# A change to a kernel

A Trainium2 kernel in raw Bass. Each change is traced through the code before it is run; then its result is given, and at the end why.

## The inputs

From the reference program:

~~~python
kernel_name = 'mk_decoder_postln_d2_seqx_r8_98fb0b'
~~~

The reference program's inputs, by name, type and shape:

~~~text
x: float32 [8, 128, 512]
ctx_4096: float32 [8, 128, 512]
mask_1x1xSxS2_ff0: float32 [1, 1, 128, 128]
L0_attn_w_down: float32 [128, 512]
L0_attn_b_down: float32 [128]
L0_attn_w_up: float32 [512, 128]
L0_attn_b_up: float32 [512]
L0_attn_gate1: float32 []
L0_attn_hy_in_w: float32 [552, 128]
L0_attn_hy_conv_w: float32 [288, 1, 7]
L0_attn_hy_conv_b: float32 [288]
L0_attn_hy_dt_bias: float32 [4]
L0_attn_hy_A_log: float32 [4]
L0_attn_hy_D: float32 [4]
L0_attn_hy_fcD_w: float32 [4, 256]
L0_attn_hy_norm_w: float32 [256]
L0_attn_hy_out_w: float32 [128, 256]
L0_xattn_Wq: float32 [1536, 512]
L0_xattn_Wk: float32 [384, 512]
L0_xattn_Wv: float32 [384, 512]
L0_xattn_Wo: float32 [512, 1536]
L0_ffn_gate_w: int32 [512, 1792]
L0_ffn_gate_z: int32 [4, 1792]
L0_ffn_gate_s: float32 [4, 1792]
L0_ffn_up_w: int32 [512, 1792]
L0_ffn_up_z: int32 [4, 1792]
L0_ffn_up_s: float32 [4, 1792]
L0_ffn_down_w: int32 [1792, 512]
L0_ffn_down_z: int32 [14, 512]
L0_ffn_down_s: float32 [14, 512]
L1_attn_w_qkv: float32 [1536, 512]
L1_attn_b_qkv: float32 [1536]
L1_attn_w_out: float32 [512, 512]
L1_attn_b_out: float32 [512]
L1_xattn_Wq: float32 [4096, 512]
L1_xattn_Wk: float32 [1024, 512]
L1_xattn_Wv: float32 [1024, 512]
L1_xattn_Wo: float32 [512, 4096]
L1_xattn_q_norm_w: float32 [128]
L1_xattn_k_norm_w: float32 [128]
L1_ffn_W: float32 [512, 512]
L1_ffn_b: float32 [512]
L1_ffn_A: float32 [8, 16, 512]
L1_ffn_B: float32 [8, 512, 16]
L1_ffn_router_W: float32 [8, 512]
L1_ffn_router_b: float32 [8]
~~~

## The kernel

This version passes the check below. Parts that the changes do not touch are left out, as marked.

~~~python
import math
from contextlib import ExitStack
import numpy as np
import concourse.bass as bass
from concourse import mybir
from concourse.alu_op_type import AluOpType as ALU
FP32 = mybir.dt.float32
F32R = mybir.dt.float32r
INT32 = mybir.dt.int32
ACT = mybir.ActivationFunctionType
AX = mybir.AxisListType.X
P = 128
B, S, D = 8, 128, 512
KC = D // P
TOK = B * S
HALF = 512
# ... lines 17 to 19 left out
def raw(ap):
    return ap.bitcast(FP32)
class Memory:
    def __init__(self, sb):
        self.xtok = sb("xtok", [P, B, D])
        self.xT_hi = sb("xT_hi", [P, KC, TOK], F32R)
        self.xT_lo = sb("xT_lo", [P, KC, TOK], F32R)
        self.cT_hi = sb("cT_hi", [P, KC, TOK], F32R)
        self.cT_lo = sb("cT_lo", [P, KC, TOK], F32R)
        self.ident, self.ones = sb("ident", [P, P]), sb("ones", [P, P])
# ... lines 30 to 32 left out
        self.norm_bank = None
class Chain:
# ... lines 35 to 40 left out
    def end(self):
        assert self.n == self.per, (self.n, self.per)
def three(pe, out, a_hi, a_lo, b_hi, b_lo, first, last):
    pe.matmul(out, a_hi, b_hi, start=first, stop=False)
    pe.matmul(out, a_lo, b_hi, start=False, stop=False)
    return pe.matmul(out, a_hi, b_lo, start=False, stop=last)
# ... lines 47 to 49 left out
def norm_vector(dve, m, s, transposed=True):
    for b in range(B):
        dve.bn_stats(m.stats[:, b, :], m.xtok[:, b, :]).then_inc(s["stats"], 1)
    dve.wait_ge(s["stats"], B)
    for b in range(B):
        dve.bn_aggr(m.meanvar[:, b, :], m.stats[:, b, :]).then_inc(s["aggr"], 1)
    dve.wait_ge(s["aggr"], B)
    dve.tensor_scalar(m.var[:, :], m.meanvar[:, :, 1], LN_EPS, None, ALU.add).then_inc(s["var"], 1)
    dve.wait_ge(s["rstd"], 1)
    for b in range(B + 2):
        if b < B:
            dve.tensor_scalar(m.xtok[:, b, :], m.xtok[:, b, :], m.meanvar[:, b, 0:1], m.rstd[:, b:b + 1],
                              ALU.subtract, ALU.mult).then_inc(s["x"], 1)
        if transposed and b >= 2:
            t = b - 2
            dve.wait_ge(s["hi"], t + 1)
            dve.tensor_tensor(m.xT_lo[:, :, t * P:(t + 1) * P], m.norm_bank[t % 2][:, :].rearrange("p (c n) -> p c n", c=KC),
                              raw(m.xT_hi[:, :, t * P:(t + 1) * P]), ALU.subtract).then_inc(s["lo"], 1)
def norm_gpsimd(pool, m, s):
    pool.wait_ge(s["var"], 1)
    pool.tensor_tensor(m.rstd[:, :], m.var[:, :], m.minus_half[:, 0:B], ALU.pow).then_inc(s["rstd"], 1)
def norm_tensor(pe, m, s):
    for b in range(B):
        pe.wait_ge(s["x"], b + 1)
        if b >= 2:
            pe.wait_ge(s["lo"], b - 1)
        for c in range(KC):
            last = pe.transpose(m.norm_bank[b % 2][:, c * P:(c + 1) * P], m.xtok[:, b, c * P:(c + 1) * P], m.ident[:, :])
        last.then_inc(s["turned"], 1)
def norm_scalar(act, m, s):
    for b in range(B):
        act.wait_ge(s["turned"], b + 1)
        act.activation(m.xT_hi[:, :, b * P:(b + 1) * P], m.norm_bank[b % 2][:, :].rearrange("p (c n) -> p c n", c=KC),
                       ACT.Copy).then_inc(s["hi"], 1)
# ... lines 84 to 91 left out
def hydra_stage(nc, m, io, sem):
    with ExitStack() as ctx:
        def sb(name, shape, dt=FP32):
            return ctx.enter_context(nc.sbuf_tensor("hy_" + name, shape, dt))
        def pb(name, n=HALF):
            return ctx.enter_context(nc.psum_tensor("hy_" + name, [P, n], FP32))
# ... lines 98 to 113 left out
        gate = sb("gate", [P, 1])
# ... lines 115 to 122 left out
        sp = [sb(f"sp{i}", [P, L * 2 * NH]) for i in range(6)]
# ... lines 124 to 137 left out
        bank = [pb(f"bank{i}") for i in range(6)]
# ... lines 139 to 145 left out
        with nc.Block() as block:
            @block.sync
            def _(sp_):
# ... lines 149 to 167 left out
            def _(pool):
# ... lines 169 to 197 left out
            def _(pe):
# ... lines 199 to 264 left out
            def _(act):
# ... lines 266 to 275 left out
                with act.Fori(0, LAYERS) as i:
# ... lines 277 to 295 left out
                    for t in range(L):
                        act.wait_ge(s["y_tr"], L * i + t + 1)
                        for c in range(2):
                            act.activation(yT[:, c, t * P:(t + 1) * P], bank[2 + t % 2][:, c * P:(c + 1) * P], ACT.Copy,
                                           scale=norm_w[:, c:c + 1]).then_inc(s["y_T"], 1)
# ... lines 301 to 304 left out
            def _(dve):
# ... lines 306 to 309 left out
                pre = Chain(dve, s["alpha"])
# ... lines 311 to 317 left out
                with dve.Fori(0, LAYERS) as i:
# ... lines 319 to 371 left out
                    for t in range(L + 1):
# ... lines 373 to 379 left out
                        if t:
                            dve.wait_ge(s["y_mm"], L * i + t)
                            dve.tensor_tensor(yz[:, t - 1, :], bank[(t - 1) % 2][:, 0:DIN], z_act[:, t - 1, :], ALU.mult).then_inc(s["yz"], 1)
# ... lines 383 to 387 left out
                dve.wait_ge(ld["up"], 48)
                dve.scalar_tensor_tensor(m.xtok[:, :, :], m.xtok[:, :, :], 2.0, bc(b_up[:, :], 1, [P, B, D]), ALU.mult, ALU.add).then_inc(s["xres"], 1)
                for h in range(2):
                    cols = slice(h * HALF, (h + 1) * HALF)
                    dve.wait_ge(s["u"], 2 * LAYERS + h + 1)
                    pre.step(dve.tensor_scalar(x_mid[:, cols], x_mid[:, cols], mix[:, 0:1], None, ALU.mult))
                    dve.scalar_tensor_tensor(hm[:, cols], uT[:, cols], mix[:, 1:2], x_mid[:, cols], ALU.mult, ALU.add).then_inc(s["mixed"], 1)
                dve.wait_ge(s["xres"], 1)
                for b in range(B):
                    dve.wait_ge(s["up_mm"], b + 1)
                    dve.tensor_tensor(m.xtok[:, b, :], m.xtok[:, b, :], bank[b % 2][:, :], ALU.add).then_inc(s["resid"], 1)
def cross0_stage(nc, m, io, sem):
    G, HD, Q = 4, 96, 4
    ROW, BLOCKS = 32, 3
    FEATS = G * HD
    KEYS = 2 * P
    UNITS = Q * B
    CTX_ITEMS = B + 2 * BLOCKS
    FILLS = UNITS
    PIECES_Q, PIECES_O = KC, BLOCKS
    STEPS = UNITS + 4
    with ExitStack() as ctx:
        def sb(name, shape, dt=FP32):
            return ctx.enter_context(nc.sbuf_tensor("xa0_" + name, shape, dt))
        def pb(name, n=HALF):
            return ctx.enter_context(nc.psum_tensor("xa0_" + name, [P, n], FP32))
        SLOT = KC * FEATS
        raw_k, raw_v = (m.pre[:, n * SLOT:(n + 1) * SLOT].rearrange("p (c n) -> p c n", c=KC) for n in range(2))
        raw_q = raw_k
        raw_o = m.pre[:, SLOT:2 * SLOT].rearrange("p (j n) -> p j n", j=BLOCKS)
        wide_hi, wide_lo = (sb(n, [P, 2, SLOT], F32R) for n in ("wide_hi", "wide_lo"))
        k_hi, k_lo, v_hi, v_lo = (w[:, n, :].rearrange("p (c n) -> p c n", c=KC) for n in range(2) for w in (wide_hi, wide_lo))
        q0_hi, q0_lo = (sb(n, [P, SLOT], F32R) for n in ("q_hi", "q_lo"))
        spare_hi, spare_lo = (x[:, 0:3, :].rearrange("p c n -> p (c n)") for x in (m.cT_hi, m.cT_lo))
        out_hi, out_lo = (x[:, 2 * TOK:2 * TOK + 2 * BLOCKS * P].rearrange("p (a n) -> p a n", a=2) for x in (spare_hi, spare_lo))
        kT = sb("kT", [P, BLOCKS, B, KEYS])
        v = sb("v", [P, B, 2, FEATS])
        qT = sb("qT", [P, 2, BLOCKS, 2 * P])
        prob = sb("prob", [P, 3, Q, KEYS])
        prT = sb("prT", [P, 2 * Q, P])
        peak, total, inv = (sb(n, [P, 3, Q]) for n in ("peak", "total", "inv"))
        score = pb("score", 4 * HALF)
        score4 = score[:, :].rearrange("p (r n) -> p r n", r=4)
        turn = pb("turn", 2 * HALF)
# ... lines 432 to 438 stand in the diff
        def wq(i):
            hi, lo = (q0_hi, q0_lo) if i % 2 == 0 else (spare_hi, spare_lo)
            return [w[:, 0:SLOT].rearrange("p (c n) -> p c n", c=KC) for w in (hi, lo)]
        def wo(i):
            return [w[:, 1 - i % 2, :].rearrange("p (j n) -> p j n", j=BLOCKS) for w in (wide_hi, wide_lo)]
        def mixed(w, c):
            return w[:, c, :].rearrange("p (g j f) -> p j g f", g=G, j=BLOCKS)
        def blocks(w, c):
            return w[:, c, :].rearrange("p (j g f) -> p j g f", g=G, j=BLOCKS)
# ... lines 448 to 451 left out
        with nc.Block() as block_:
            @block_.sync
            def _(sp):
                src = io["wq0"].rearrange("(c p) (g i n) -> p c g i n", p=P, g=G, i=Q)
                out = io["wo0"].rearrange("(g i j f) n -> f g i j n", g=G, i=Q, j=BLOCKS)
                for i in range(Q):
                    if i == 0:
                        sp.wait_ge(s["k_lo"], KC)
                    else:
                        sp.wait_ge(s["split_q"], PIECES_Q * i)
                    for g in range(G):
                        sp.dma_start(raw_q[:, :, g * HD:(g + 1) * HD], src[:, :, g, i, :]).then_inc(s["ld_q"], 16)
                    if i == 0:
                        sp.wait_ge(s["v_lo"], 1)
                    else:
# ... lines 467 to 472 stand in the diff
                    one = m.ones[:, 0:1].unsqueeze(2).unsqueeze(2).to_broadcast(list(src.shape)) if len(src.shape) == 4 else \
                        bc(m.ones[:, 0:1], 2, [P, 1, src.shape[2]])
                    pool.tensor_tensor(hi, src, one, ALU.mult).then_inc(s["hi"], 1)
                    pool.wait_ge(s["hi"], n)
                    pool.tensor_tensor(lo, src, raw(hi), ALU.subtract).then_inc(done, 1)
                def split_q(i, c):
                    if c == 0:
                        pool.wait_ge(s["ld_q"], 16 * G * (i + 1))
                        if i == 1:
                            pool.wait_ge(s["pre_mm"], CTX_ITEMS)
                        if i >= 2:
                            pool.wait_ge(s["q_mm"], B * (i - 1))
                    hi, lo = wq(i)
                    split(mixed(raw_q, c), blocks(hi, c), blocks(lo, c), s["split_q"], (PIECES_Q + PIECES_O) * i + c + 1)
                def split_o(i, j):
                    if j == 0:
                        pool.wait_ge(s["ld_o"], 16 * G * (i + 1))
                        if i < 2:
                            pool.wait_ge(s["pre_mm"], CTX_ITEMS + (B if i == 0 else B + 2 * BLOCKS))
                        else:
                            pool.wait_ge(s["rows"], B * (i - 1))
                    hi, lo = wo(i)
                    split(raw_o[:, j:j + 1, :], hi[:, j:j + 1, :], lo[:, j:j + 1, :], s["split_o"],
                          (PIECES_Q + PIECES_O) * i + PIECES_Q + j + 1)
                norm_gpsimd(pool, m, n0)
                for c in range(PIECES_Q):
                    split_q(0, c)
                for j in range(PIECES_O):
                    split_o(0, j)
                for t in range(STEPS):
                    u = t - 3
                    if UNITS - B <= u < UNITS:
                        batch_rstd(pool, m, n1, u % B)
                    if t < UNITS:
                        pool.wait_ge(s["inv"], t + 1)
                        pool.tensor_tensor(prob[:, t % 3, :, :], prob[:, t % 3, :, :], bc(inv[:, t % 3, :], 2, [P, Q, KEYS]),
# ... lines 509 to 516 left out
            def _(pe):
                def keys(out, x_hi, x_lo, j, h):
                    cols = slice(h * HALF, (h + 1) * HALF)
# ... lines 520 to 522 left out
                def values_of(out, x_hi, x_lo, b):
                    cols = slice(b * P, (b + 1) * P)
# ... lines 525 to 527 left out
                def queries(f, out):
                    p = f // 2
                    i, cols = p // 4, slice(p % 4 * 2 * P, (p % 4 + 1) * 2 * P)
                    if f % (2 * 4) == 0:
                        pe.wait_ge(s["split_q"], PIECES_Q * (i + 1))
                    hi, lo = wq(i)
# ... lines 534 to 565 left out
                def scores(u):
# ... lines 567 to 573 left out
                    for j in range(BLOCKS):
                        for r in range(G):
                            part = slice(r * ROW, (r + 1) * ROW)
# ... lines 577 to 602 left out
                def out_rows(u):
                    i = u // B
                    pe.wait_ge(s["out_lo"], u + 1)
                    pe.wait_ge(s["q"], min(u + 6, FILLS))
                    if u % B == 0:
                        pe.wait_ge(s["split_o"], PIECES_O * (i + 1))
                    if u:
                        pe.wait_ge(s["add"], u)
                    hi, lo = wo(i)
                    for j in range(BLOCKS):
                        cols = slice(j * P, (j + 1) * P)
                        last = three(pe, rows[:, :], out_hi[:, u % 2, cols], out_lo[:, u % 2, cols], hi[:, j, :], lo[:, j, :],
                                     j == 0, j == BLOCKS - 1)
                    last.then_inc(s["rows"], 1)
# ... lines 617 to 641 left out
            def _(act):
# ... lines 643 to 707 left out
            def _(dve):
                dve.wait_ge(s["v_hi"], 1)
                dve.tensor_tensor(v_lo, raw_v, raw(v_hi), ALU.subtract).then_inc(s["v_lo"], 1)
                for c in range(KC):
                    dve.wait_ge(s["k_hi"], c + 1)
                    dve.tensor_tensor(blocks(k_lo, c), mixed(raw_k, c), raw(blocks(k_hi, c)), ALU.subtract).then_inc(s["k_lo"], 1)
# ... lines 714 to 730 left out
                        dve.tensor_tensor(m.xtok[:, b, :], m.xtok[:, b, :], rows[:, :], ALU.add).then_inc(s["add"], 1)
# ... lines 732 to 748 left out
def cross1_stage(nc, m, io, sem):
    G, HD, Q = 8, 128, 4
    UNITS = G * B
    QW, KW = Q * HD, 2 * HD
    PIECES_Q, PIECES_KV, PIECES_O = 4, 2, 4
    STEPS = UNITS + 4
    with ExitStack() as ctx:
        def sb(name, shape, dt=FP32):
            return ctx.enter_context(nc.sbuf_tensor("xa1_" + name, shape, dt))
        def pb(name):
            return ctx.enter_context(nc.psum_tensor("xa1_" + name, [P, HALF], FP32))
# ... lines 760 to 767 left out
        v_hi, v_lo = (sb(n, [P, 3, HD], F32R) for n in ("v_hi", "v_lo"))
        prob = sb("prob", [P, 2, Q, S])
        pr_hi, pr_lo = (sb(n, [P, Q, S], F32R) for n in ("pr_hi", "pr_lo"))
        peak, total, inv = (sb(n, [P, 2, Q]) for n in ("peak", "total", "inv"))
        out_hi, out_lo = (sb(n, [P, 2, Q, S], F32R) for n in ("out_hi", "out_lo"))
        qp, kvp, qt, kt, score, turn, mixed, rows = (pb(n) for n in ("qp", "kvp", "qt", "kt", "score", "turn", "mixed", "rows"))
# ... lines 774 to 778 left out
        with nc.Block() as block:
            @block.sync
            def _(sp):
# ... lines 782 to 803 left out
            def _(pool):
                def split(src, hi, lo, done, n):
                    one = bc(m.ones[:, 0:1], 2, [P, src.shape[1], src.shape[2]])
                    pool.tensor_tensor(hi, src, one, ALU.mult).then_inc(s["hi"], 1)
# ... lines 808 to 816 left out
                def split_q(g, i):
# ... lines 818 to 823 left out
                def split_o(g, i):
# ... lines 825 to 856 left out
            def _(pe):
                def project_kv(u):
                    g, b = u // B, u % B
                    cols = slice(b * P, (b + 1) * P)
# ... lines 861 to 871 left out
                def project_q(u):
                    g, b = u // B, u % B
                    cols = slice(b * P, (b + 1) * P)
# ... lines 875 to 916 left out
                def out_rows(u):
                    g = u // B
                    pe.wait_ge(s["out_lo"], u + 1)
                    if u % B == 0:
                        pe.wait_ge(s["split_o"], PIECES_O * (g + 1))
                    if u:
                        pe.wait_ge(s["add"], u)
                    for h in range(Q):
                        last = three(pe, rows[:, :], out_hi[:, u % 2, h, :], out_lo[:, u % 2, h, :],
                                     o_hi[:, g % 2, h, :], o_lo[:, g % 2, h, :], h == 0, h == Q - 1)
                    last.then_inc(s["rows"], 1)
# ... lines 928 to 963 left out
            def _(act):
# ... lines 965 to 1015 left out
            def _(dve):
# ... lines 1017 to 1026 left out
                for t in range(STEPS):
                    u = t - 2
                    if 0 <= u < UNITS:
# ... lines 1030 to 1032 left out
                        dve.reciprocal(inv[:, u % 2, :], total[:, u % 2, :]).then_inc(s["inv"], 1)
                    u = t - 4
                    if 0 <= u:
# ... lines 1036 to 1039 left out
                        dve.tensor_tensor(m.xtok[:, b, :], m.xtok[:, b, :], rows[:, :], ALU.add).then_inc(s["add"], 1)
# ... lines 1041 to 1044 left out
                    if t < UNITS:
# ... lines 1046 to 1048 left out
                        dve.tensor_tensor(v_lo[:, t % 3, :], kvp[:, HD:KW], raw(v_hi[:, t % 3, :]), ALU.subtract).then_inc(s["v_lo"], 1)
                    u = t - 2
                    if 0 <= u < UNITS:
# ... lines 1052 to 1054 left out
                        dve.tensor_tensor(pr_lo[:, :, :].rearrange("p h n -> p (h n)"), turn[:, :],
                                          raw(pr_hi[:, :, :]).rearrange("p h n -> p (h n)"), ALU.subtract).then_inc(s["pr_lo"], 1)
                    if t < UNITS:
# ... lines 1058 to 1060 left out
                        dve.tensor_reduce(ssq[:, 0:Q], qn[:, :, :], AX, ALU.add).then_inc(s["ssq"], 1)
# ... lines 1062 to 1067 left out
                    if 0 <= u < UNITS:
                        dve.wait_ge(s["score"], u + 1)
                        if u >= 2:
                            dve.wait_ge(s["turn"], u - 1)
                        dve.tensor_tensor(prob[:, u % 2, :, :], score[:, :].rearrange("p (h n) -> p h n", h=Q),
                                          bc(mask[:, :], 1, [P, Q, S]), ALU.add).then_inc(s["masked"], 1)
# ... lines 1074 to 1078 left out
                    if u >= UNITS - B:
                        batch_low(dve, m, n4, u % B, kt[:, :])
                    if t < UNITS:
# ... lines 1082 to 1085 left out
                        dve.tensor_tensor(qn[:, :, :], qp[:, :].rearrange("p (h n) -> p h n", h=Q), bc(rs[:, 0:Q], 2, [P, Q, HD]),
                                          ALU.mult).then_inc(s["qn"], 1)
                        dve.tensor_scalar(kn[:, :], kvp[:, 0:HD], rs[:, Q:Q + 1], None, ALU.mult).then_inc(s["kn"], 1)
                    u = t - 2
                    if 0 <= u < UNITS:
                        dve.wait_ge(s["out_hi"], u + 1)
                        if u >= 2:
                            dve.wait_ge(s["rows"], u - 1)
                        dve.tensor_tensor(out_lo[:, u % 2, :, :].rearrange("p h n -> p (h n)"), mixed[:, :],
                                          raw(out_hi[:, u % 2, :, :]).rearrange("p h n -> p (h n)"), ALU.subtract).then_inc(s["out_lo"], 1)
INNER = 1792
# ... lines 1097 to 1256 stand in the diff
AC = AH // HC
def batch_stats(dve, m, s, b):
    dve.bn_stats(m.stats[:, b, :], m.xtok[:, b, :]).then_inc(s["stats"], 1)
    dve.wait_ge(s["stats"], b + 1)
    dve.bn_aggr(m.meanvar[:, b, :], m.stats[:, b, :]).then_inc(s["aggr"], 1)
    dve.wait_ge(s["aggr"], b + 1)
    dve.tensor_scalar(m.var[:, b:b + 1], m.meanvar[:, b, 1:2], LN_EPS, None, ALU.add).then_inc(s["var"], 1)
def batch_rstd(pool, m, s, b):
    pool.wait_ge(s["var"], b + 1)
    pool.tensor_tensor(m.rstd[:, b:b + 1], m.var[:, b:b + 1], m.minus_half[:, 0:1], ALU.pow).then_inc(s["rstd"], 1)
def batch_scale(dve, m, s, b):
    dve.wait_ge(s["rstd"], b + 1)
    dve.tensor_scalar(m.xtok[:, b, :], m.xtok[:, b, :], m.meanvar[:, b, 0:1], m.rstd[:, b:b + 1],
                      ALU.subtract, ALU.mult).then_inc(s["x"], 1)
def batch_turn(pe, m, s, b, bank):
    pe.wait_ge(s["x"], b + 1)
    for c in range(KC):
        last = pe.transpose(bank[:, c * P:(c + 1) * P], m.xtok[:, b, c * P:(c + 1) * P], m.ident[:, :])
    last.then_inc(s["turned"], 1)
def batch_high(act, m, s, b, bank):
    act.wait_ge(s["turned"], b + 1)
    act.activation(m.xT_hi[:, :, b * P:(b + 1) * P], bank.rearrange("p (c n) -> p c n", c=KC), ACT.Copy).then_inc(s["hi"], 1)
def batch_low(dve, m, s, b, bank):
    dve.wait_ge(s["hi"], b + 1)
    dve.tensor_tensor(m.xT_lo[:, :, b * P:(b + 1) * P], bank.rearrange("p (c n) -> p c n", c=KC),
                      raw(m.xT_hi[:, :, b * P:(b + 1) * P]), ALU.subtract).then_inc(s["lo"], 1)
def self_stage(nc, m, io, sem):
    UNITS = B * AC
    PAIR = 2 * P
    ROW = 32
# ... lines 1287 to 1289 left out
    with ExitStack() as ctx:
        def sb(name, shape, dt=FP32):
            return ctx.enter_context(nc.sbuf_tensor("sa_" + name, shape, dt))
        def pb(name, n=HALF):
            return ctx.enter_context(nc.psum_tensor("sa_" + name, [P, n], FP32))
# ... lines 1295 to 1313 left out
        peak, total, inv = (sb(n, [P, 3, HC]) for n in ("peak", "total", "inv"))
        score = pb("score", 4 * HALF)
        score4 = score[:, :].rearrange("p (j n) -> p j n", j=4)
        turn = pb("turn", HC * S)
# ... lines 1318 to 1323 left out
        def pair_qk(pe, p, c, q_out, k_out):
            cols = slice(p * PAIR, (p + 1) * PAIR)
# ... lines 1326 to 1348 left out
        with nc.Block() as block:
            @block.sync
            def _(sp):
                cols = io["w_qkvT"].rearrange("(c p) n -> p c n", p=P)
# ... lines 1353 to 1364 left out
            def _(pool):
# ... lines 1366 to 1369 left out
                pool.tensor_tensor(w_lo[:, :, D:2 * D], raw_k, raw(w_hi[:, :, D:2 * D]), ALU.subtract).then_inc(s["k_lo"], 1)
# ... lines 1371 to 1387 left out
            def _(pe):
# ... lines 1389 to 1422 left out
                def out_rows(b):
                    pe.wait_ge(s["oT_lo"], AC * (b + 1))
                    pe.wait_ge(s["o_lo"], 1)
                    for c in range(AC):
                        last = three(pe, proj[:, :], oT_hi[:, b % 2, c, :], oT_lo[:, b % 2, c, :], wo_hi[:, c, :], wo_lo[:, c, :],
                                     c == 0, c == AC - 1)
                    last.then_inc(s["rows"], 1)
# ... lines 1430 to 1474 left out
            def _(act):
# ... lines 1476 to 1541 left out
            def _(dve):
# ... lines 1543 to 1551 left out
                dve.tensor_copy(wv_hi[:, :, :], raw_v).then_inc(s["v_hi"], 1)
                dve.wait_ge(s["v_hi"], 1)
                dve.tensor_tensor(wv_lo[:, :, :], raw_v, raw(wv_hi[:, :, :]), ALU.subtract).then_inc(s["v_lo"], 1)
# ... lines 1555 to 1563 left out
                        dve.tensor_tensor(m.xtok[:, b, :], m.xtok[:, b, :], proj[:, :], ALU.add).then_inc(s["add"], 1)
# ... lines 1565 to 1597 left out
def lora_stage(nc, m, io, sem):
    with ExitStack() as ctx:
        def sb(name, shape, dt=FP32):
            return ctx.enter_context(nc.sbuf_tensor("lo_" + name, shape, dt))
        def pb(name):
            return ctx.enter_context(nc.psum_tensor("lo_" + name, [P, HALF], FP32))
# ... lines 1604 to 1615 left out
        low = [pb(f"low{i}") for i in range(2)]
        rows = [pb(f"rows{i}") for i in range(2)]
# ... lines 1618 to 1622 left out
        with nc.Block() as block:
            @block.sync
            def _(sp):
# ... lines 1626 to 1636 left out
            def _(pool):
                pool.wait_ge(s["ld_w"], 48)
                pool.wait_ge(s["hi"], 2)
                pool.tensor_tensor(w_lo[:, :, :], w_raw[:, :, :], raw(w_hi[:, :, :]), ALU.subtract).then_inc(s["lo"], 1)
                pool.tensor_tensor(b_lo[:, :], b_raw[:, :], raw(b_hi[:, :]), ALU.subtract).then_inc(s["lo"], 1)
                norm_gpsimd(pool, m, n5)
            @block.tensor
            def _(pe):
# ... lines 1645 to 1649 left out
                pe.wait_ge(s["lo"], 1)
                for n in range(2):
# ... lines 1652 to 1654 left out
                    last.then_inc(s["low"], 1)
                pe.wait_ge(s["wide"], 1)
                pe.matmul(small[:, 64:64 + B], wide[:, :, :].rearrange("b e r -> b (e r)"), m.ident[0:B, 0:B], start=True, stop=True).then_inc(s["route"], 1)
                pe.wait_ge(s["lo"], 2)
                for b in range(B):
# ... lines 1660 to 1665 left out
                    three(pe, rows[b % 2][:, :], t_hi[:, b, :], t_lo[:, b, :], b_hi[:, :], b_lo[:, :], False, True).then_inc(s["rows"], 1)
            @block.scalar
            def _(act):
# ... lines 1669 to 1671 left out
            def _(dve):
                ch = Chain(dve, s["chain"])
                for src, dst in ((m.xT_hi, q_hi), (m.xT_lo, q_lo)):
                    ch.step(dve.tensor_reduce(dst[:, :, :].rearrange("p c b -> p (c b)"),
                                              raw(src[:, :, :]).rearrange("p c (b s) -> p (c b) s", s=S)[:, :, Q_FIRST:Q_END], AX, ALU.add))
# ... lines 1677 to 1679 left out
                dve.tensor_copy(w_hi[:, :, :], w_raw[:, :, :]).then_inc(s["hi"], 1)
                dve.tensor_copy(b_hi[:, :], b_raw[:, :]).then_inc(s["hi"], 1)
# ... lines 1682 to 1691 left out
                dve.wait_ge(s["low"], 2)
                for n in range(2):
                    bs = slice(4 * n, 4 * n + 4)
                    ch.step(dve.tensor_tensor(t[:, bs, :], low[n][:, :].rearrange("p (b s) -> p b s", b=4), bc(route[:, bs], 2, [P, 4, S]), ALU.mult))
                dve.tensor_copy(t_hi[:, :, :], t[:, :, :]).then_inc(s["t_hi"], 1)
                dve.wait_ge(s["t_hi"], 1)
                dve.tensor_tensor(t_lo[:, :, :], t[:, :, :], raw(t_hi[:, :, :]), ALU.subtract).then_inc(s["t_lo"], 1)
                dve.tensor_tensor(m.xtok[:, :, :], m.xtok[:, :, :], bc(bias[:, :], 1, [P, B, D]), ALU.add).then_inc(s["res"], 1)
                dve.wait_ge(s["res"], 1)
                for b in range(B):
                    dve.wait_ge(s["rows"], b + 1)
                    dve.tensor_tensor(m.xtok[:, b, :], m.xtok[:, b, :], rows[b % 2][:, :], ALU.add).then_inc(s["add"], 1)
# ... lines 1704 to 1710 stand in the diff
            return ctx.enter_context(nc.sbuf_tensor(name, shape, dt))
# ... lines 1712 to 1717 stand in the diff
                early.close()
            def sem(name):
                used.append(nc.alloc_semaphore(name))
                return used[-1]
            stage(nc, m, io, sem)
            if n < len(STAGES) - 1:
                nc.clear_and_free_semaphores(used)
                nc.all_engine_barrier()
def own_features():
# ... lines 1727 to 1732 left out
def kernel(**inputs):
# ... lines 1734 to 1738 left out
    host = {
        "x": a["x"], "xT": T(a["x"].reshape(TOK, D)),
# ... lines 1741 to 1745 left out
        "ctxT": T(a["ctx_4096"].reshape(TOK, D)), "mask": a["mask_1x1xSxS2_ff0"],
        **{w.lower() + n: T(a[f"L{n}_xattn_{w}"]) for n in "01" for w in ("Wq", "Wk", "Wv", "Wo")},
        **{f"{w}_{x}": a[f"L0_ffn_{w}_{x}"] for w in ("gate", "up", "down") for x in "wzs"},
        "w_qkvT": T(a["L1_attn_w_qkv"]), "b_qkv": a["L1_attn_b_qkv"], "w_oT": T(a["L1_attn_w_out"]), "b_out": a["L1_attn_b_out"],
        "own": own_features(), "alibi": alibi_bias(),
        "f_wT": T(a["L1_ffn_W"]), "f_b": a["L1_ffn_b"], "f_aT": T(a["L1_ffn_A"].reshape(E_ * R_, D)),
        "f_bT": np.ascontiguousarray(a["L1_ffn_B"].transpose(0, 2, 1)).reshape(E_ * R_, D),
# ... lines 1753 to 1756 left out
    arrays, io = {}, {}
# ... lines 1758 to 1760 left out
        io[name] = tensor
    io["out"] = nc.dram_tensor("out", (B, S, D), FP32, kind="ExternalOutput").ap()
# ... lines 1763 to 1765 left out
~~~

## The check

Each version is built for the chip and then run in the instruction-level simulator with its race detector on. The run must end, and the outputs must be finite and agree with the reference within bounds. A version can fail by a data race, a semaphore race, a deadlock, NaN or inf, wrong values, a read of memory that it has not written, or a refusal by the build. The simulator fills memory that was never written with NaN and refuses most reads of bytes that still belong to an earlier tile. The race detector takes semaphore waits and drains, with what follows from them, as order. Queue order serves between TensorE's matmuls and transposes, except in the row-tile case below; on another engine it does not order a compute instruction's write after an earlier compute instruction's read, whatever the distance. It also counts as data races, when nothing orders them, two engines on one PSUM bank and 32-partition quadrant, reads included; two matmuls from different row tiles of one tiling mode into one bank and quadrant; and two Pool instructions in which different Q7 cores both read or both write the same 16 partitions, the cores being counted from each operand's start partition. A wait on an engine's compute instruction covers its earlier compute instructions. Most reads of SBUF or PSUM bytes last written under another tensor's name are refused, padding included.

## Change 1, to the kernel above

~~~diff
--- before.py
+++ after.py
@@ -432,7 +432,7 @@
         pv, rows = pb("pv"), pb("rows")
         m.norm_bank = [pv, rows]
         s = {n: sem("xa0_" + n) for n in (
-            "k_hi", "k_lo", "v_hi", "v_lo", "ld_q", "ld_o", "hi", "split_q", "split_o", "pre_mm", "pre_ev", "q_mm", "q",
+            "k_hi", "k_lo", "v_hi", "v_lo", "ld_q", "ld_o", "ld_next", "hi", "split_q", "split_o", "pre_mm", "pre_ev", "q_mm", "q",
             "score", "peak", "exp", "inv", "norm", "turn", "prT", "pv", "out_hi", "out_lo", "rows", "add")}
         n0 = norm_sems(sem, "n0")
         n1 = norm_sems(sem, "n1")
@@ -467,6 +467,11 @@
                         sp.wait_ge(s["split_o"], PIECES_O * i)
                     for g in range(G):
                         sp.dma_start(raw_o[g * ROW:(g + 1) * ROW, :, :], out[:, g, i, :, :]).then_inc(s["ld_o"], 16)
+                ffn_scales(sp, io, m.scales, s["ld_next"])
+                sp.wait_ge(s["split_q"], PIECES_Q * Q)
+                sp.wait_ge(s["split_o"], PIECES_O * Q)
+                ffn_stage_inputs(sp, io, *ffn_stage_buffer(m.pre), 0, s["ld_next"])
+                sp.wait_ge(s["ld_next"], 96)
             @block_.gpsimd
             def _(pool):
                 def split(src, hi, lo, done, n):
@@ -1097,160 +1102,244 @@
 MT = 2
 TURNS = INNER // (MT * P)
 WIDE = MT * P
+TILES = INNER // P
+def ffn_stage_inputs(sp, io, dest_q, dest_z, g, done):
+    cols = slice(g * WIDE, (g + 1) * WIDE)
+    for n, w in enumerate(("gate", "up")):
+        sp.dma_start(dest_q[:, :, n, :], io[w + "_w"].rearrange("(c p) n -> p c n", p=P)[:, :, cols]).then_inc(done, 16)
+        sp.dma_start(dest_z[:, :, n, :], io[w + "_z"][:, cols].partition_broadcast(P)).then_inc(done, 16)
+def ffn_stage_buffer(flat):
+    return [flat[:, n * KC * 2 * WIDE:(n + 1) * KC * 2 * WIDE].bitcast(INT32).rearrange("p (c a n) -> p c a n", c=KC, a=2) for n in range(2)]
+def ffn_scales(sp, io, dest, done):
+    for n, w in enumerate(("gate", "up")):
+        sp.dma_start(dest[n * KC * TILES:(n + 1) * KC * TILES, :], io[w + "_s"].rearrange("g (t n) -> (g t) n", n=P)).then_inc(done, 16)
 def ffn0_stage(nc, m, io, sem):
+    UNITS = 4 * TURNS
+    RING = 6
+    LAST = TURNS - 1
     with ExitStack() as ctx:
         def sb(name, shape, dt=FP32):
             return ctx.enter_context(nc.sbuf_tensor("ff_" + name, shape, dt))
         def pb(name):
             return ctx.enter_context(nc.psum_tensor("ff_" + name, [P, HALF], FP32))
-        gu_q, gu_z = (sb(n, [P, KC, 2, WIDE], INT32) for n in ("gu_q", "gu_z"))
-        gu_s, gu_w = (sb(n, [P, KC, 2, WIDE]) for n in ("gu_s", "gu_w"))
-        gu_hi, gu_lo = (sb(n, [P, KC, 2, WIDE], F32R) for n in ("gu_hi", "gu_lo"))
+        other = sb("other", [P, 2 * KC * 2 * WIDE])
+        stage = [ffn_stage_buffer(m.pre), ffn_stage_buffer(other)]
+        w = sb("w", [P, 2, KC, 2, WIDE], F32R)
+        sT = sb("sT", [P, 2, KC, TILES])
+        acc = sb("acc", [P, 2, 4, HALF])
         dn_q, dn_z = (sb(n, [P, MT, D], INT32) for n in ("dn_q", "dn_z"))
         dn_s, dn_w = (sb(n, [P, MT, D]) for n in ("dn_s", "dn_w"))
-        dn_hi, dn_lo = (sb(n, [P, MT, D], F32R) for n in ("dn_hi", "dn_lo"))
-        act_g = sb("act_g", [P, 2, HALF])
-        h = sb("h", [P, 2, HALF])
-        h_hi, h_lo = (sb(n, [P, MT, TOK], F32R) for n in ("h_hi", "h_lo"))
-        gate = [pb(f"gate{i}") for i in range(2)]
-        up = [pb(f"up{i}") for i in range(2)]
+        dn_hi, dn_lo = (sb(n, [P, 2, MT, D], F32R) for n in ("dn_hi", "dn_lo"))
+        h_hi, h_lo = (x[:, :, :].rearrange("p (a k) n -> p a k n", a=2) for x in (m.cT_hi, m.cT_lo))
+        ring = [pb(f"ring{i}") for i in range(RING)]
         rows = [pb(f"rows{i}") for i in range(2)]
-        m.norm_bank = gate
         s = {n: sem("ff_" + n) for n in (
-            "ld_gu", "ld_dn", "sub_gu", "sub_dn", "w_gu", "w_dn", "hi_gu", "hi_dn", "lo_gu", "lo_dn", "gate",
-            "up", "silu", "h", "h_hi", "h_lo", "rows", "add")}
+            "ld_even", "ld_odd", "ld_dn", "w_first", "w", "sT_mm", "sT", "grp", "ca", "cd", "sum", "silu", "h", "h_hi", "h_lo",
+            "dn_sub", "dn_w", "dn_hi", "dn_lo", "rows", "add")}
         n2 = norm_sems(sem, "n2")
-        CHAINS = 2 * MT
+        mid, end, drain = {}, {}, []
+        for n in range(4, 4 * LAST):
+            g, j = n // 4, n % 4
+            mid[n], end[n] = [(g - 1, 2 * j)], [(g - 1, 2 * j + 1)]
+        n = 4 * LAST
+        for j in range(2):
+            mid[n + j] = [(LAST - 1, 4 * j), (LAST - 1, 4 * j + 1)]
+            end[n + j] = [(LAST - 1, 4 * j + 2), (LAST - 1, 4 * j + 3)]
+        end[n + 2], mid[n + 3], end[n + 3] = [(LAST, 0)], [(LAST, 1)], [(LAST, 2)]
+        drain = [(LAST, b) for b in range(3, B)]
+        def column(n, i):
+            t = MT * (n // 4) + n % MT
+            return sT[:, i // 4, i % 4, t:t + 1]
         with nc.Block() as block:
             @block.sync
             def _(sp):
-                def load(g):
-                    sp.wait_ge(s["sub_gu"], g)
-                    sp.wait_ge(s["w_gu"], g)
-                    cols = bass.ds(g * WIDE, WIDE)
-                    for n, w in enumerate(("gate", "up")):
-                        q, z, sc = (io[f"{w}_{x}"] for x in "wzs")
-                        sp.dma_start(gu_q[:, :, n, :], q.rearrange("(c p) n -> p c n", p=P)[:, :, cols]).then_inc(s["ld_gu"], 16)
-                        sp.dma_start(gu_z[:, :, n, :], z[:, cols].partition_broadcast(P)).then_inc(s["ld_gu"], 16)
-                        sp.dma_start(gu_s[:, :, n, :], sc[:, cols].partition_broadcast(P)).then_inc(s["ld_gu"], 16)
-                    sp.wait_ge(s["sub_dn"], g)
-                    sp.wait_ge(s["w_dn"], g)
-                    rows_ = bass.ds(g * MT, MT)
-                    sp.dma_start(dn_q[:, :, :], io["down_w"].rearrange("(m p) n -> p m n", p=P)[:, rows_, :]).then_inc(s["ld_dn"], 16)
-                    sp.dma_start(dn_z[:, :, :], io["down_z"][rows_, :].partition_broadcast(P)).then_inc(s["ld_dn"], 16)
-                    sp.dma_start(dn_s[:, :, :], io["down_s"][rows_, :].partition_broadcast(P)).then_inc(s["ld_dn"], 16)
-                load(0)
-                with sp.Fori(1, TURNS) as g:
-                    load(g)
+                for g in range(TURNS):
+                    if g:
+                        if g >= 3:
+                            sp.wait_ge(s["w"], KC * (g - 2))
+                        elif g == 2:
+                            sp.wait_ge(s["w_first"], KC)
+                        ffn_stage_inputs(sp, io, *stage[g % 2], g, s["ld_odd" if g % 2 else "ld_even"])
+                        sp.wait_ge(s["dn_sub"], g)
+                        sp.wait_ge(s["dn_w"], MT * g)
+                    part = slice(g * MT, (g + 1) * MT)
+                    sp.dma_start(dn_q[:, :, :], io["down_w"].rearrange("(m p) n -> p m n", p=P)[:, part, :]).then_inc(s["ld_dn"], 16)
+                    sp.dma_start(dn_z[:, :, :], io["down_z"][part, :].partition_broadcast(P)).then_inc(s["ld_dn"], 16)
+                    sp.dma_start(dn_s[:, :, :], io["down_s"][part, :].partition_broadcast(P)).then_inc(s["ld_dn"], 16)
             @block.gpsimd
             def _(pool):
-                def scale(g):
-                    pool.wait_ge(s["sub_gu"], g + 1)
-                    pool.tensor_tensor(gu_w[:, :, :, :], gu_w[:, :, :, :], gu_s[:, :, :, :], ALU.mult).then_inc(s["w_gu"], 1)
-                    pool.wait_ge(s["sub_dn"], g + 1)
-                    pool.tensor_tensor(dn_w[:, :, :], dn_w[:, :, :], dn_s[:, :, :], ALU.mult).then_inc(s["w_dn"], 1)
-                def low(g):
-                    pool.wait_ge(s["hi_gu"], g + 1)
-                    pool.tensor_tensor(gu_lo[:, :, :, :], gu_w[:, :, :, :], raw(gu_hi[:, :, :, :]), ALU.subtract).then_inc(s["lo_gu"], 1)
-                    pool.wait_ge(s["hi_dn"], g + 1)
-                    pool.tensor_tensor(dn_lo[:, :, :], dn_w[:, :, :], raw(dn_hi[:, :, :]), ALU.subtract).then_inc(s["lo_dn"], 1)
-                scale(0)
-                low(0)
-                with pool.Fori(1, TURNS) as g:
-                    scale(g)
-                    low(g)
-                norm_gpsimd(pool, m, n2)
+                def low(n):
+                    g, half, k = n // 4, n % 4 // 2, n % MT
+                    cols = slice(half * HALF, (half + 1) * HALF)
+                    pool.wait_ge(s["h_hi"], n + 1)
+                    pool.tensor_tensor(h_lo[:, g % 2, k, cols], acc[:, n % 2, 2, :], raw(h_hi[:, g % 2, k, cols]),
+                                       ALU.subtract).then_inc(s["h_lo"], 1)
+                def total(n, a):
+                    pool.wait_ge(s["cd"], 4 * n + 2 + 2 * a)
+                    pool.tensor_tensor(acc[:, n % 2, 2 * a, :], acc[:, n % 2, 2 * a, :], acc[:, n % 2, 2 * a + 1, :], ALU.add).then_inc(s["sum"], 1)
+                def product(n):
+                    pool.wait_ge(s["silu"], n + 1)
+                    pool.wait_ge(s["sum"], 2 * n + 2)
+                    pool.tensor_tensor(acc[:, n % 2, 2, :], acc[:, n % 2, 0, :], acc[:, n % 2, 2, :], ALU.mult).then_inc(s["h"], 1)
+                for n in range(UNITS):
+                    g, j = n // 4, n % 4
+                    if n:
+                        low(n - 1)
+                    total(n, 0)
+                    if j == 0:
+                        pool.wait_ge(s["dn_sub"], g + 1)
+                        for k in range(MT):
+                            pool.tensor_tensor(dn_w[:, k, :], dn_w[:, k, :], dn_s[:, k, :], ALU.mult).then_inc(s["dn_w"], 1)
+                    total(n, 1)
+                    product(n)
+                low(UNITS - 1)
+                for b in range(B):
+                    batch_rstd(pool, m, n2, b)
             @block.tensor
             def _(pe):
-                def group(g):
-                    pe.wait_ge(s["lo_gu"], g + 1)
-                    for j in range(CHAINS):
-                        half, k = j // MT, j % MT
-                        cols = slice(half * HALF, (half + 1) * HALF)
-                        pe.wait_ge(s["h"], CHAINS * g + max(j - 1, 0))
-                        for n, (bank, done) in enumerate(((gate[j % 2], s["gate"]), (up[j % 2], s["up"]))):
-                            for c in range(KC):
-                                last = three(pe, bank[:, :], gu_hi[:, c, n, k * P:(k + 1) * P], gu_lo[:, c, n, k * P:(k + 1) * P],
-                                             m.xT_hi[:, c, cols], m.xT_lo[:, c, cols], c == 0, c == KC - 1)
-                            last.then_inc(done, 1)
-                    pe.wait_ge(s["lo_dn"], g + 1)
-                    for b in range(B):
-                        pe.wait_ge(s["h_lo"], CHAINS * g + MT * (b // 4 + 1))
-                        pe.wait_ge(s["add"], B * g + max(b - 1, 0))
-                        for k in range(MT):
-                            last = three(pe, rows[b % 2][:, :], h_hi[:, k, b * P:(b + 1) * P], h_lo[:, k, b * P:(b + 1) * P],
-                                         dn_hi[:, k, :], dn_lo[:, k, :], k == 0, k == MT - 1)
-                        last.then_inc(s["rows"], 1)
-                group(0)
-                with pe.Fori(1, TURNS) as g:
-                    group(g)
-                norm_tensor(pe, m, n2)
+                def group(n, i):
+                    q = 8 * n + i
+                    g, half, k, c, a = n // 4, n % 4 // 2, n % MT, i % 4, i // 4
+                    cols = slice(half * HALF, (half + 1) * HALF)
+                    if q >= RING:
+                        pe.wait_ge(s["cd"] if i % 2 else s["ca"], (q - RING) // 2 + 1)
+                    elif q == RING - 1:
+                        pe.wait_ge(s["sT"], 1)
+                    f = slice(k * P, (k + 1) * P)
+                    bank = ring[q % RING]
+                    pe.matmul(bank[:, :], w[:, g % 2, c, a, f], m.xT_hi[:, c, cols], start=True, stop=False)
+                    pe.matmul(bank[:, :], w[:, g % 2, c, a, f], m.xT_lo[:, c, cols], start=False, stop=True).then_inc(s["grp"], 1)
+                def out_rows(g, b):
+                    r = B * g + b
+                    half = b // 4
+                    pe.wait_ge(s["dn_lo"], MT * (g + 1))
+                    pe.wait_ge(s["h_lo"], 4 * g + 2 * (half + 1))
+                    if r >= 2:
+                        pe.wait_ge(s["add"], r - 1)
+                    for k in range(MT):
+                        last = three(pe, rows[r % 2][:, :], h_hi[:, g % 2, k, b * P:(b + 1) * P], h_lo[:, g % 2, k, b * P:(b + 1) * P],
+                                     dn_hi[:, g % 2, k, :], dn_lo[:, g % 2, k, :], k == 0, k == MT - 1)
+                    last.then_inc(s["rows"], 1)
+                def turn(b):
+                    if b == 0:
+                        pe.wait_ge(s["cd"], 4 * UNITS)
+                        pe.wait_ge(s["ca"], 4 * UNITS)
+                    if b >= 2:
+                        pe.wait_ge(n2["lo"], b - 1)
+                    batch_turn(pe, m, n2, b, ring[b % 2][:, :])
+                pe.transpose(ring[RING - 1][:, 0:2 * KC * TILES], m.scales[0:2 * KC * TILES, :],
+                             m.ident[0:2 * KC * TILES, 0:2 * KC * TILES]).then_inc(s["sT_mm"], 1)
+                for n in range(UNITS):
+                    g, j = n // 4, n % 4
+                    if n == 0:
+                        pe.wait_ge(s["w_first"], KC)
+                    elif j == 0:
+                        pe.wait_ge(s["w"], KC * g)
+                    for i in range(4):
+                        group(n, i)
+                    for r in mid.get(n, ()):
+                        out_rows(*r)
+                    for i in range(4, 8):
+                        group(n, i)
+                    for r in end.get(n, ()):
+                        out_rows(*r)
+                for n, r in enumerate(drain):
+                    out_rows(*r)
+                    if n:
+                        turn(n - 1)
+                for b in range(len(drain) - 1, B):
+                    turn(b)
             @block.scalar
             def _(act):
-                def group(g):
-                    for j in range(CHAINS + 1):
-                        if j < CHAINS:
-                            act.wait_ge(s["gate"], CHAINS * g + j + 1)
-                            act.activation(act_g[:, j % 2, :], gate[j % 2][:, :], ACT.Silu).then_inc(s["silu"], 1)
-                        if j:
-                            n = j - 1
-                            half, k = n // MT, n % MT
-                            act.wait_ge(s["h"], CHAINS * g + n + 1)
-                            act.wait_ge(s["rows"], B * g)
-                            act.activation(h_hi[:, k, half * HALF:(half + 1) * HALF], h[:, n % 2, :], ACT.Copy).then_inc(s["h_hi"], 1)
-                group(0)
-                with act.Fori(1, TURNS) as g:
-                    group(g)
-                norm_scalar(act, m, n2)
+                def part(n, i):
+                    act.wait_ge(s["grp"], 8 * n + i + 1)
+                    act.activation(acc[:, n % 2, i // 2, :], ring[(8 * n + i) % RING][:, :], ACT.Copy, scale=column(n, i)).then_inc(s["ca"], 1)
+                def high(n):
+                    g, half, k = n // 4, n % 4 // 2, n % MT
+                    act.wait_ge(s["h"], n + 1)
+                    if g >= 2:
+                        act.wait_ge(s["rows"], B * (g - 1))
+                    act.activation(h_hi[:, g % 2, k, half * HALF:(half + 1) * HALF], acc[:, n % 2, 2, :], ACT.Copy).then_inc(s["h_hi"], 1)
+                act.wait_ge(s["sT_mm"], 1)
+                act.activation(sT[:, :, :, :].rearrange("p a c t -> p (a c t)"), ring[RING - 1][:, 0:2 * KC * TILES], ACT.Copy).then_inc(s["sT"], 1)
+                act.wait_ge(s["sT"], 1)
+                for n in range(UNITS):
+                    g, j = n // 4, n % 4
+                    if n >= 2:
+                        act.wait_ge(s["h_lo"], n - 1)
+                    part(n, 0)
+                    part(n, 2)
+                    if n:
+                        high(n - 1)
+                    if j == 1:
+                        for k in range(MT):
+                            act.wait_ge(s["dn_w"], MT * g + k + 1)
+                            if g >= 2 and k == 0:
+                                act.wait_ge(s["rows"], B * (g - 1))
+                            act.activation(dn_hi[:, g % 2, k, :], dn_w[:, k, :], ACT.Copy).then_inc(s["dn_hi"], 1)
+                    act.wait_ge(s["sum"], 2 * n + 1)
+                    act.activation(acc[:, n % 2, 0, :], acc[:, n % 2, 0, :], ACT.Silu).then_inc(s["silu"], 1)
+                    part(n, 4)
+                    part(n, 6)
+                high(UNITS - 1)
+                for b in range(B):
+                    batch_high(act, m, n2, b, ring[b % 2][:, :])
             @block.vector
             def _(dve):
-                def subtract(g):
-                    dve.wait_ge(s["ld_gu"], 96 * (g + 1))
-                    dve.wait_ge(s["lo_gu"], g)
-                    dve.tensor_tensor(gu_w[:, :, :, :], gu_q[:, :, :, :], gu_z[:, :, :, :], ALU.subtract).then_inc(s["sub_gu"], 1)
-                    dve.wait_ge(s["ld_dn"], 48 * (g + 1))
-                    dve.wait_ge(s["lo_dn"], g)
-                    dve.tensor_tensor(dn_w[:, :, :], dn_q[:, :, :], dn_z[:, :, :], ALU.subtract).then_inc(s["sub_dn"], 1)
-                def high_gu(g):
-                    dve.wait_ge(s["w_gu"], g + 1)
-                    dve.wait_ge(s["up"], CHAINS * g)
-                    dve.tensor_copy(gu_hi[:, :, :, :], gu_w[:, :, :, :]).then_inc(s["hi_gu"], 1)
-                def high_dn(g):
-                    dve.wait_ge(s["w_dn"], g + 1)
-                    dve.wait_ge(s["rows"], B * g)
-                    dve.tensor_copy(dn_hi[:, :, :], dn_w[:, :, :]).then_inc(s["hi_dn"], 1)
-                def group(g, last):
-                    for j in range(CHAINS + 1):
-                        if j < CHAINS:
-                            dve.wait_ge(s["silu"], CHAINS * g + j + 1)
-                            dve.wait_ge(s["up"], CHAINS * g + j + 1)
-                            dve.wait_ge(s["h_lo"], CHAINS * g + max(j - 1, 0))
-                            dve.tensor_tensor(h[:, j % 2, :], act_g[:, j % 2, :], up[j % 2][:, :], ALU.mult).then_inc(s["h"], 1)
-                        if j:
-                            n = j - 1
-                            half, k = n // MT, n % MT
-                            dve.wait_ge(s["h_hi"], CHAINS * g + n + 1)
-                            dve.tensor_tensor(h_lo[:, k, half * HALF:(half + 1) * HALF], h[:, n % 2, :],
-                                              raw(h_hi[:, k, half * HALF:(half + 1) * HALF]), ALU.subtract).then_inc(s["h_lo"], 1)
-                        if j == 1 and not last:
-                            subtract(g + 1)
-                    if not last:
-                        high_gu(g + 1)
-                    for b in range(B):
-                        dve.wait_ge(s["rows"], B * g + b + 1)
-                        dve.wait_ge(s["add"], B * g + b)
-                        dve.tensor_tensor(m.xtok[:, b, :], m.xtok[:, b, :], rows[b % 2][:, :], ALU.add).then_inc(s["add"], 1)
-                    if not last:
-                        high_dn(g + 1)
-                subtract(0)
-                high_gu(0)
-                high_dn(0)
-                group(0, False)
-                with dve.Fori(1, TURNS - 1) as g:
-                    group(g, False)
-                group(TURNS - 1, True)
-                dve.wait_ge(s["add"], B * TURNS)
-                norm_vector(dve, m, n2)
+                def part(n, i):
+                    dve.wait_ge(s["grp"], 8 * n + i + 1)
+                    dve.wait_ge(s["ca"], 4 * n + i // 2 + 1)
+                    dve.scalar_tensor_tensor(acc[:, n % 2, i // 2, :], ring[(8 * n + i) % RING][:, :], column(n, i), acc[:, n % 2, i // 2, :],
+                                             ALU.mult, ALU.add).then_inc(s["cd"], 1)
+                def add_rows(g, b):
+                    r = B * g + b
+                    dve.wait_ge(s["rows"], r + 1)
+                    if g:
+                        dve.wait_ge(s["add"], r - B + 1)
+                    dve.tensor_tensor(m.xtok[:, b, :], m.xtok[:, b, :], rows[r % 2][:, :], ALU.add).then_inc(s["add"], 1)
+                q, z = stage[0]
+                for c in range(KC):
+                    dve.tensor_tensor(w[:, 0, c, :, :], q[:, c, :, :], z[:, c, :, :], ALU.subtract).then_inc(s["w_first"], 1)
+                dve.wait_ge(s["sT"], 1)
+                for n in range(UNITS):
+                    g, j = n // 4, n % 4
+                    for r in end.get(n - 1, ()):
+                        add_rows(*r)
+                    if j == 0:
+                        dve.wait_ge(s["ld_dn"], 48 * (g + 1))
+                        if g:
+                            dve.wait_ge(s["dn_lo"], MT * g)
+                        dve.tensor_tensor(dn_w[:, :, :], dn_q[:, :, :], dn_z[:, :, :], ALU.subtract).then_inc(s["dn_sub"], 1)
+                    part(n, 1)
+                    part(n, 3)
+                    if g < LAST:
+                        q, z = stage[(g + 1) % 2]
+                        if j == 0:
+                            dve.wait_ge(s["ld_even" if g % 2 else "ld_odd"], 64 * ((g + 1) // 2 if g % 2 else g // 2 + 1))
+                            dve.wait_ge(s["grp"], 32 * g)
+                        dve.tensor_tensor(w[:, (g + 1) % 2, j, :, :], q[:, j, :, :], z[:, j, :, :], ALU.subtract).then_inc(s["w"], 1)
+                    for r in mid.get(n, ()):
+                        add_rows(*r)
+                    part(n, 5)
+                    part(n, 7)
+                    if j == 1:
+                        for k in range(MT):
+                            dve.wait_ge(s["dn_hi"], MT * g + k + 1)
+                            dve.tensor_tensor(dn_lo[:, g % 2, k, :], dn_w[:, k, :], raw(dn_hi[:, g % 2, k, :]), ALU.subtract).then_inc(s["dn_lo"], 1)
+                for r in end[UNITS - 1]:
+                    add_rows(*r)
+                for b in range(B):
+                    if b >= 3:
+                        add_rows(LAST, b)
+                    if b >= 5:
+                        batch_low(dve, m, n2, b - 5, ring[(b - 5) % 2][:, :])
+                    dve.wait_ge(s["add"], B * LAST + b + 1)
+                    batch_stats(dve, m, n2, b)
+                    if b:
+                        batch_scale(dve, m, n2, b - 1)
+                batch_scale(dve, m, n2, B - 1)
+                for b in range(3, B):
+                    batch_low(dve, m, n2, b, ring[b % 2][:, :])
 AH = 32
 AD = D // AH
 HC = P // AD
@@ -1704,7 +1793,7 @@
                 dve.wait_ge(s["add"], B)
                 norm_vector(dve, m, n5, transposed=False)
 STAGES = (hydra_stage, cross0_stage, ffn0_stage, self_stage, cross1_stage, lora_stage)
-PREFETCHED = 2
+PREFETCHED = 3
 def program(nc, io):
     with ExitStack() as ctx:
         def sb(name, shape, dt=FP32):
@@ -1712,6 +1801,7 @@
         m = Memory(sb)
         early = ctx.enter_context(ExitStack())
         m.pre = early.enter_context(nc.sbuf_tensor("pre", [P, KC * TOK], FP32))
+        m.scales = early.enter_context(nc.sbuf_tensor("scales", [P, P], FP32))
         for n, stage in enumerate(STAGES):
             used = []
             if n == PREFETCHED:
~~~

### Trace

1. Hunks in order.
- cross0 semaphores: adds `ld_next`.
- cross0 sync: loads `m.scales` (2 DMAs), waits on `split_q` and `split_o`, loads gate/up tile 0 into `m.pre` (4 DMAs), waits for 96.
- ffn0: rewritten. `stage` pair (`m.pre`, `other`), `w`, `sT`, `acc`, doubled `dn_hi/dn_lo`, `h_hi/h_lo` inside `m.cT_hi/lo`, six `ring` banks, two `rows` banks, 21 semaphores, and a tail built on the `batch_*` helpers.
- `PREFETCHED` 2 to 3; new `m.scales` [P, P].

2. Space. cross0 bytes per partition: Memory 16384 + 4·16384 + 1024 = 82944; `pre` 16384; `scales` 512; wide 24576, q 12288, kT 24576, v 24576, qT 6144, prob 12288, prT 4096, small 144, together 108688. The sum is 208528, plus Memory's left-out lines (stats, meanvar and other small ones, a few hundred bytes). The Trainium skill's SBUF page gives about 208 KiB usable, 212992, so some 4 KB remain. ffn0: 82944 + 16896 + other 16384 + w 16384 + sT 448 + acc 16384 + dn 16384 + dn_hi/lo 16384 = 182208; fits. hydra grows by 512 bytes, its total not printed. PSUM: 6 + 2 = 8 banks.

3. Does the prefetch overwrite live `m.pre`? `raw_q` is elements 0..1535 and `raw_o` 1536..3071. `split_q` reaches 4·4 = 16 and `split_o` 3·4 = 12 only after the last Pool reads. raw_k and raw_v readers were covered by `k_lo` ≥ KC and `v_lo` ≥ 1. The stage buffer is 2·2048 = 4096 elements, exactly `pre`. Increments: 32 + 64 = 96, the full total. `early.close()` now comes before stage 3, so both tensors are alive in ffn0.

4. Scales. 56 rows per matrix, 112 in all; [4, 1792] viewed "(g t) n" merges since 14·128 = 1792. PE transposes `m.scales[0:112]` into ring[5], ACT copies it to `sT`; flat index a·56 + c·14 + t matches "(a c t)". Rows 112..127 are never read. ACT and DVE both wait `sT` ≥ 1 before using `column`. At q = 5 PE waits `sT`, so ring[5] is not rewritten early.

5. Ring counts. For q = 8n+i ≥ 6, PE waits (q−6)//2+1 on `ca` or `cd`. q−6 keeps the parity of i, and part(n,i) brings its counter to 4n + i//2 + 1 = q//2 + 1. Trip q = 6: ca ≥ 1, which is part(0,0). q = 11: cd ≥ 3, part(0,5), bank 5. Last, q = 223 (n = 27, i = 7): cd ≥ 109, part(27,1). Readers wait `grp` = q+1, so no bank has PE and a reader together.

6. `w` double buffer. g = 0 uses `w_first` = 4. During g, DVE writes half (g+1)%2 after `grp` ≥ 32g, which finishes group g−1, the last reader. PE waits `w` ≥ 4g. Stage loads: g = 1 into unused `other`; g = 2 after `w_first` 4; g = 3 after w ≥ 4. Load counts: at g = 1, ld_even 64·1 (tile 2); at g = 2, ld_odd 64·2 (tile 3); at g = 5, ld_even 64·3 (tile 6). Two loads of one semaphore are never outstanding together.

7. `acc[n%2]` reuse. ACT waits `h_lo` ≥ n−1, that is low(n−2), which follows product(n−2) and, through `h_hi`, high(n−2). Does Pool's own write-after-read need a wait? total(n,0) waits `cd`, DVE waited `ca`, ACT waited `h_lo`: ordered. total(n,a) waits cd ≥ 4n+2+2a, both slots finished. Silu waits `sum` ≥ 2n+1; product waits `silu` and sum ≥ 2n+2. No open access.

8. Down weights. DVE rewrites `dn_w` after `dn_lo` ≥ 2g, which is behind `dn_hi` and `dn_w`. sync reloads dn after dn_sub ≥ g and dn_w ≥ 2g. `dn_hi[g%2]` waits rows ≥ 8(g−1), all of g−2. `dn_lo` inherits this through `dn_hi`. `h_hi[g%2]` carries the same rows wait; `h_lo` follows `h_hi`. cT itself was already overwritten in part by the spares in cross0 (within chunks 0 to 2), so it no longer holds the whole context, and each h element is written before out_rows reads it (`h_lo` ≥ 4g+2 or 4g+4).

9. Row order. mid[n], end[n] yield b = 0..7 for j = 0..3; DVE adds mid[n] in unit n and end[n] at the start of n+1, the same order. PE waits add ≥ r−1, which frees bank r%2. At n = 24 mid holds rows 0, 1 of tile 5: row 1 waits the add of tile 4's row 7, done at DVE's start of n = 24. Rows 2, 3 wait adds of 0, 1, in DVE's mid. (6,0) in end[26] needs h_lo ≥ 26, which is low(25) at Pool's n = 26, fed by high(25) in ACT's n = 26 after parts 0 and 2. That closes without a cycle.

10. Is there a cycle at j = 1? ACT: parts 0, 2, high(n−1), dn_hi, silu, parts 4, 6. dn_hi needs `dn_w`, made by Pool one unit earlier after total(n−1,0). DVE waits `dn_hi` only after parts 5 and 7, which need ACT's later parts; ACT does not need DVE's dn_lo. At n = 0, Pool's total needs cd ≥ 2, which DVE gives before its `ld_odd` wait. No cycle.

11. Tail. PE: out 3, out 4, turn 0, out 5, turn 1, out 6, turn 2, out 7, turn 3, turns 4..7. turn(2) waits lo ≥ 1, low(0) at DVE b = 5 after add 5; out 5 precedes it. turn(3) waits low(1) at b = 6 after add 6; out 6 precedes. add 7 needs out 7, after turn 2, whose needs are met. turn(0) waits ca and cd = 112, so rings 0 and 1 are drained. xT_hi is rewritten after `turned`, behind every PE read. bn_stats waits `add` ≥ 48+b+1; scale waits rstd behind stats, aggr, var.

12. Legality. Part on DVE has one PSUM tensor input, and its [P, 1] scalar and second input are in SBUF. Pool touches no PSUM. Copy with a pointer scale already occurs in hydra. `w` in F32R holds q−z integers with no low part; their range is not printed, but small quantised codes need few mantissa bits. Scale is per feature and group c, applied to each c's own bank before summing, so the algebra agrees. The old `m.norm_bank = gate` is gone; this stage no longer calls norm_tensor. Whether self_stage sets its own lies in left-out lines.

13. Weighing. No fault found. The riskiest new access is ACT overwriting `acc[n%2]`, closed by `act.wait_ge(s["h_lo"], n - 1)`; after it come cross0's 4 KB of space and the unsplit `w`. The forecast is a pass.

Verdict before the run: it passes the check (chance of passing: 86 in 100).

### Result

The version passed the check. It also gave the right result on a Trainium2 chip.

## Why change 1 passed

A near version failed with a semaphore race:

~~~text
SemaphoreRace: SP (I-5282) increments semaphore 100:ff_ld_gu from 64 to 80 and is not ordered after DVE (I-7301)'s wait for it >= 64, which can be met by SP (I-5272) (incremented it to 16), SP (I-5273) (incremented it to 32), SP (I-5274) (incremented it to 48), SP (I-5275) (incremented it to 64) and also by SP (I-5273) (incremented it to 32), SP (I-5274) (incremented it to 48), SP (I-5275) (incremented it to 64) and this update: on hardware the wait may pass after either.
~~~

From that version to this one:

~~~diff
--- before.py
+++ after.py
@@ -1135,5 +1135,5 @@
         rows = [pb(f"rows{i}") for i in range(2)]
         s = {n: sem("ff_" + n) for n in (
-            "ld_gu", "ld_dn", "w_first", "w", "sT_mm", "sT", "grp", "ca", "cd", "sum", "silu", "h", "h_hi", "h_lo",
+            "ld_even", "ld_odd", "ld_dn", "w_first", "w", "sT_mm", "sT", "grp", "ca", "cd", "sum", "silu", "h", "h_hi", "h_lo",
             "dn_sub", "dn_w", "dn_hi", "dn_lo", "rows", "add")}
         n2 = norm_sems(sem, "n2")
@@ -1160,5 +1160,5 @@
                         elif g == 2:
                             sp.wait_ge(s["w_first"], KC)
-                        ffn_stage_inputs(sp, io, *stage[g % 2], g, s["ld_gu"])
+                        ffn_stage_inputs(sp, io, *stage[g % 2], g, s["ld_odd" if g % 2 else "ld_even"])
                         sp.wait_ge(s["dn_sub"], g)
                         sp.wait_ge(s["dn_w"], MT * g)
@@ -1316,5 +1316,5 @@
                         q, z = stage[(g + 1) % 2]
                         if j == 0:
-                            dve.wait_ge(s["ld_gu"], 64 * (g + 1))
+                            dve.wait_ge(s["ld_even" if g % 2 else "ld_odd"], 64 * ((g + 1) // 2 if g % 2 else g // 2 + 1))
                             dve.wait_ge(s["grp"], 32 * g)
                         dve.tensor_tensor(w[:, (g + 1) % 2, j, :, :], q[:, j, :, :], z[:, j, :, :], ALU.subtract).then_inc(s["w"], 1)
~~~

The easiest place to break was the gate/up double buffer. Before tile 2's load, SP has waited only for `w_first` ≥ 4, `dn_sub` ≥ 1 and `dn_w` ≥ 2. DVE and Pool can post all of these before DVE waits for tile 1, so tiles 1 and 2 may be in flight together.

In the near version both raise `ld_gu`. The message shows it: I-5272 to I-5275 bring it to 64, and I-5282, likely tile 2's first DMA, takes it to 80. The wait for ≥ 64 could be met with I-5282 in place of I-5272.

This version issues with `s["ld_odd" if g % 2 else "ld_even"]`, so tile 2 cannot count towards tile 1's wait. The next load on `ld_odd` is tile 3, behind `sp.wait_ge(s["w"], KC * (g - 2))`, here `w` ≥ 4. DVE posts that only after its `ld_odd` wait has passed. Tile 4 on `ld_even` likewise waits for `w` ≥ 8.

The rule is in the message and in the Trainium skill's DMA page: two DMAs in flight on one semaphore can satisfy a wait for less than their total before the earlier one has landed; the page's cure, used here, is one semaphore per in-flight slot.

The trace in hindsight. The forecast was right. Step 6 decided it: it ran the parity counts (64·1 for tile 2, 64·2 for tile 3, 64·3 for tile 6, all of which recount) and held that loads of one semaphore never overlap. The `w` ≥ 4 wait it lists for g = 3 supports that, though the step does not tie the two together. Step 13 ranked other places as riskiest.

Recounted: 208528 and 182208 bytes, `cd` ≥ 109 at q = 223, `add` ≥ 40 for row 1 of tile 5, 112 at the first turn.

Step 2 left Memory's unseen lines open, and step 12 rested on a guess about the code range of `w` and on `self_stage`'s unprinted lines. The pass settles all three for the check's inputs.

To carry over. When a load loop is double-buffered so that two tiles' DMAs can be in flight, check that each buffer has its own completion semaphore and that the next load on that semaphore waits for something posted after the consumer's wait, or after the earlier load's full count has arrived.
